# A change to a kernel

A Trainium2 kernel in raw Bass. Each change is traced through the code before it is run; then its result is given, and at the end why.

## The inputs

The reference program's inputs, by name, type and shape:

~~~text
x: float32 [64, 64, 128]
ctx_1024: float32 [64, 64, 128]
itok_BxS2_0_2047: int32 [64, 64]
mask_BxSxS2_bf1: bool [64, 64, 64]
g_xattn: float32 [4]
g_ffn: float32 [4]
L0_xattn_Wq: float32 [128, 128]
L0_xattn_bq: float32 [128]
L0_xattn_Wk: float32 [128, 128]
L0_xattn_bk: float32 [128]
L0_xattn_Wv: float32 [128, 128]
L0_xattn_bv: float32 [128]
L0_xattn_Wo: float32 [128, 128]
L0_xattn_bo: float32 [128]
L0_ffn_w_gate: int32 [384, 128]
L0_ffn_w_up: int32 [384, 128]
L0_ffn_w_down: int32 [128, 384]
L1_xattn_Wk: float32 [128, 128]
L1_xattn_bk: float32 [128]
L1_xattn_Wq: float32 [128, 128]
L1_xattn_bq: float32 [128]
L1_xattn_Wv: float32 [128, 128]
L1_xattn_bv: float32 [128]
L1_xattn_Wo: float32 [128, 128]
L1_xattn_bo: float32 [128]
L1_ffn_router_w: float32 [128, 8]
L1_ffn_router_b: float32 [8]
L1_ffn_w1: float32 [8, 128, 256]
L1_ffn_w2: float32 [8, 128, 256]
L1_ffn_w3: float32 [8, 256, 128]
L2_xattn_W_q: float32 [128, 128]
L2_xattn_b_q: float32 [128]
L2_xattn_W_k: float32 [128, 128]
L2_xattn_b_k: float32 [128]
L2_xattn_W_v: float32 [128, 128]
L2_xattn_b_v: float32 [128]
L2_xattn_W_o: float32 [128, 128]
L2_xattn_b_o: float32 [128]
L2_ffn_w_fc: float32 [512, 128]
L2_ffn_b_fc: float32 [512]
L2_ffn_w_proj: float32 [128, 512]
L2_ffn_b_proj: float32 [128]
L3_xattn_Wq: float32 [128, 128]
L3_xattn_bq: float32 [128]
L3_xattn_Wk: float32 [128, 128]
L3_xattn_bk: float32 [128]
L3_xattn_Wv: float32 [128, 128]
L3_xattn_bv: float32 [128]
L3_xattn_Wo: float32 [128, 128]
L3_xattn_bo: float32 [128]
L3_ffn_gate_w: float32 [512, 128]
L3_ffn_up_w: float32 [512, 128]
L3_ffn_down_w: float32 [128, 512]
L3_ffn_s_in: float32 [1]
L3_ffn_s_in_down: float32 [1]
~~~

## The kernel

This version passes the check below. Parts that the changes do not touch are left out, as marked.

~~~python
from contextlib import ExitStack
import concourse.bass as bass
from concourse import mybir
F32 = mybir.dt.float32
BF16 = mybir.dt.bfloat16
I32 = mybir.dt.int32
U32 = mybir.dt.uint32
U8 = mybir.dt.uint8
ALU = mybir.AluOpType
ACT = mybir.ActivationFunctionType
AX = mybir.AxisListType
P = 128
B, S, D = 64, 64, 128
T = B * S // P
NS = 2
IT = T // NS
H, HD = 16, 8
RG, NP = 4, 8
VW = HD + 1
SCALE = HD ** -0.5
MASKED = 2.0 ** 100
F0, F0C = 384, 3
E, CAP, EH = 8, 1024, 256
HALF = CAP // 2
SLOTS = E * CAP
F2 = 512
Q32, Q16 = 32, 16
XW, QW = NS * D, NS * (D + F2)
QMAX = 3 * F2
EXPONENT = 0x7F800000
STAGES = 8
LN_AFTER = {0: 0, 1: 1, 2: 2, 4: 3, 5: 4, 6: 5}
C_ID, C_TRI, C_ONE, C_DUP, C_CAUSAL = 0, 128, 256, 384, 512
C_PAR, C_PAIR, C_REV, C_EPS, C_HALF = 576, 593, 580, 588, 590
C_SIX = 591
C_END = 601
def flamingo(nc, x_d, ctx_d, mask_d, gx_d, gf_d, attn_d, f0_d, moe_d, f2_d, f3_d, const_d, out_d):
    def attention_order(eng, half):
        def peeled(t):
            half(t % NS, *((t + d) // NS if 0 <= t + d < T else None for d in (0, 4, 3, 1, -1, -2, -3)))
        for t in range(4):
            peeled(t)
        with eng.Fori(0, IT - 4) as j:
            half(0, j + 2, j + 4, j + 3, j + 2, j + 1, j + 1, j)
            half(1, j + 2, j + 4, j + 4, j + 3, j + 2, j + 1, j + 1)
        for t in range(T - 4, T + 3):
            peeled(t)
    def ffn_order(eng, half):
        half(0, 0, None, None, None, None)
        half(1, 0, 0, None, None, None)
        half(0, 1, 0, 0, None, None)
        half(1, 1, 1, 0, 0, None)
        with eng.Fori(0, IT - 2) as j:
            half(0, j + 2, j + 1, j + 1, j, j)
            half(1, j + 2, j + 2, j + 1, j + 1, j)
        half(0, None, IT - 1, IT - 1, IT - 2, IT - 2)
        half(1, None, None, IT - 1, IT - 1, IT - 2)
        half(0, None, None, None, IT - 1, IT - 1)
        half(1, None, None, None, None, IT - 1)
    def pair_order(eng, step):
        step(0, 0, None, None, None)
        step(1, 1, None, 0, None)
        step(2, 2, 0, 1, None)
        with eng.Fori(0, IT - 3) as j:
            step(j + 3, j + 3, j + 1, j + 2, j)
        step(IT, None, IT - 2, IT - 1, IT - 3)
        step(IT + 1, None, IT - 1, None, IT - 2)
        step(IT + 2, None, None, None, IT - 1)
    with ExitStack() as stack:
        def sb(name, shape, dt=F32):
            return stack.enter_context(nc.sbuf_tensor(name, shape, dt))
        def sem(name):
            return stack.enter_context(nc.semaphore(name))
        def sems(name):
            return [sem(f"{name}{s}") for s in range(NS)]
        slots_d = [nc.dram_tensor(f"slots{k}", [SLOTS, D], F32, kind="Internal").ap() for k in range(2)]
        eo_d = nc.dram_tensor("expert_out", [SLOTS, D], F32, kind="Internal").ap()
# ... lines 78 to 85 left out
        six, twelve = cst[:, C_SIX:C_SIX + 1], cst[:, C_SIX + 1:C_SIX + 2]
# ... lines 87 to 146 left out
        hT_both = sb("hT", [P, NS, 2, HALF])
        zero = hT_both[:, :, :, :].rearrange("p s c n -> p (s c n)")
        q_in = zero[:, 0:QW]
        q_r = sb("q_r", [P, QMAX])
        q_m = sb("q_m", [P, QMAX])
        bst_all = q_m[:, 0:T * 6]
        q_out = sb("q_out", [P, QW], BF16)
        kT = [a[:, 0:NP * P].rearrange("d (p k) -> d p k", p=NP) for a in (q_r, q_m)]
        q_s = sb("q_s", [P, 4, QMAX // Q16])
        gs_w = sb("gs_w", [P, QMAX // Q16])
        gscale = sb("gscale", [P, QW // Q16])
        xq = [q_out[:, s * D:(s + 1) * D] for s in range(NS)]
        hq = [q_out[:, XW + s * F2:XW + (s + 1) * F2] for s in range(NS)]
        hid_in = [q_in[:, XW + s * F2:XW + (s + 1) * F2] for s in range(NS)]
        sc_all = sb("sc_all", [P, T * E])
        r_a = sb("r_a", [P, T * E])
        oh = sb("oh", [P, 2, T * E])
        m_k = sb("m_k", [P, 2, T])
        r_k = sb("r_k", [P, 2, T])
# ... lines 166 to 175 left out
        hT = [hT_both[:, s, :, :] for s in range(NS)]
# ... lines 177 to 179 left out
        ps = stack.enter_context(nc.psum_tensor("ps", [P, 8, 512], F32))
        def bank(s, n):
            return ps[:, 4 * s + n, :]
        def bank_b(s, n):
            return ps[:, 4 * s + n, :].bitcast(BF16)
# ... lines 185 to 194 left out
        xn_ready, xnT_psum, xnT_ready, y_ready, x_done = (sems(n) for n in ("xn_ready", "xnT_psum", "xnT_ready", "y_ready", "x_done"))
# ... lines 196 to 201 left out
        h_psum, hid_ready, hqT_psum, hqT_ready = (sems(n) for n in ("h_psum", "hid_ready", "hqT_psum", "hqT_ready"))
        quant_step, quotients, clip_step, clipped, q_ready = (sems(n) for n in (
            "quant_step", "quotients", "clip_step", "clipped", "q_ready"))
# ... lines 205 to 243 left out
            def load_weights(p, e):
                for n in range(2):
                    sp.dma_start(ew[p][:, n, :], moe_d[2 + n].rearrange("e d h -> d e h")[:, bass.ds(e, 1), :].rearrange("d e h -> d (e h)")
                                 ).then_inc(ew_in[p], 16)
                sp.dma_start(ew[p][:, 2, :].rearrange("p (c d) -> p c d", d=D),
                             moe_d[4].rearrange("e (c p) d -> p (e c) d", p=P)[:, bass.ds(2 * e, 2), :]).then_inc(ew_in[p], 16)
            def load_slots(s, e):
                for k in range(2):
                    sp.dma_start(ga[s][k].rearrange("p (c d) -> p c d", d=D),
                                 slots_d[k].rearrange("(n p) d -> p n d", p=P)[:, bass.ds(8 * e + 4 * s, 4), :]).then_inc(slots_in[s], 16)
            def store_eo(s, e):
                sp.wait_ge(eo_ready[s], e + 2)
                sp.dma_start(eo_d.rearrange("(n p) d -> p n d", p=P)[:, bass.ds(8 * e + 4 * s, 4), :],
                             eo_sb[:, bass.ds((2 * e + s) * HALF, HALF)].rearrange("p (c d) -> p c d", d=D)).then_inc(eo_stored[s], 16)
# ... lines 258 to 262 left out
            def expert(e, p, more_slots, more_weights):
                if more_slots:
                    for s in range(NS):
                        sp.wait_ge(gT_psum[s], e + 1)
                        load_slots(s, e + 1)
                if more_weights:
                    for s in range(NS):
                        sp.wait_ge(eo_psum[s], e + 1)
                    load_weights(p, e + 2)
                for s in range(NS):
                    store_eo(s, e)
# ... lines 274 to 286 left out
        def _(pe):
# ... lines 288 to 310 left out
            def turn_xn(k, i, s):
                pe.wait_ge(xn_ready[s], IT * k + i + 1)
                nc.tensor.transpose(bank(s, 0)[:, 0:P], xn[s][:, :], ident).then_inc(xnT_psum[s], 1)
            def attention(l):
                k = 2 * l
                def half(x, new, fetch, further, ahead, other, old, oldest):
                    y = 1 - x
                    if old is not None:
                        pe.wait_ge(p_ready[x], IT * l + old + 1)
                    if new is not None:
                        turn_xn(k, new, x)
                        pe.wait_ge(ctxt_ready[x], IT * l + new + 1)
                        nc.tensor.matmul(bank(x, 1)[:, 0:P], wk[l][:, :], ctxt[x][:, :, 0, :], start=True, stop=True).then_inc(k_psum[x], 1)
                    if old is not None:
                        for b in range(2):
                            for r in range(RG):
                                heads = vbd[x][:, b * H * VW + r * 4 * VW:b * H * VW + (r + 1) * 4 * VW].rearrange("p (a h w) -> p a h w", a=2, h=2)
                                dst = bank(x, 2)[b * S:(b + 1) * S, r * 4 * VW:(r + 1) * 4 * VW].rearrange("p (a h w) -> p a h w", a=2, h=2)
                                probs = pr[x][:, b, r * P:(r + 1) * P].rearrange("p (q h) -> p h q", h=2)
                                for h2 in range(2):
                                    last = nc.tensor.matmul(dst[:, :, h2, :], probs[:, h2, :], heads[:, :, h2, :], start=True, stop=True,
                                                            skip_group_check=True)
                        last.then_inc(o_psum[x], 1)
                    if new is not None:
                        pe.wait_ge(xnT_ready[x], IT * k + new + 1)
                        for b in range(2):
                            twice = ctxt[x][:, b, :, :].rearrange("d r q -> d (r q)")
                            nc.tensor.matmul(bank(x, 0)[:, (2 + b) * P:(3 + b) * P], twice, wv[l][:, :], start=True, stop=True)
                        nc.tensor.matmul(bank(x, 0)[:, P:2 * P], wq[l][:, :], xnT[x][:, :], start=True, stop=True).then_inc(q_psum[x], 1)
                    if other is not None:
                        for b in range(2):
                            pe.wait_ge(sm_ready[y], 2 * (IT * l + other) + b + 1)
                            for r in range(RG):
                                c = b * 512 + r * P
                                last = nc.tensor.transpose(bank(y, b)[:, r * P:(r + 1) * P], sm[y][:, c:c + P], ident)
                        last.then_inc(smT_psum[y], 1)
                    if oldest is not None:
                        pe.wait_ge(x_done[y], IT * k + oldest + 1)
                    if old is not None:
                        pe.wait_ge(o_ready[x], IT * l + old + 1)
                        nc.tensor.transpose(bank(y, 3)[:, 0:P], o_sb[x][:, :], ident).then_inc(oT_psum[x], 1)
                    if new is not None:
                        if l == 1:
                            for b in range(2):
                                lowered = amask[:, bass.ds(((new * NS + x) * 2 + b) * S, S)].unsqueeze(1).broadcast_to([S, NP, S])
                                nc.tensor.matmul(bank(x, 2 + b), dup_b[:, :], lowered, start=True, stop=False)
                        pe.wait_ge(qbd_ready[x], IT * l + new + 1)
                        pe.wait_ge(k_ready[x], IT * l + new + 1)
                        for b in range(2):
                            nc.tensor.matmul(bank(x, 2 + b), qbd[x][:, b * S:(b + 1) * S, :].rearrange("d q h -> d (q h)"),
                                             kT[x][:, :, b * S:(b + 1) * S], start=(l != 1), stop=True).then_inc(s_psum[x], 1)
                    if old is not None:
                        pe.wait_ge(oT_ready[x], IT * l + old + 1)
                        nc.tensor.matmul(bank(y, 3)[:, P:2 * P], oT[x][:, :], wo[l][:, :], start=True, stop=True).then_inc(y_ready[x], 1)
                attention_order(pe, half)
# ... lines 366 to 385 left out
            def router(x, then, ahead, now, last_one, older):
                if ahead is not None:
                    turn_xn(3, ahead, 1 - x)
                if now is not None:
                    pe.wait_ge(xnT_ready[x], IT * 3 + now + 1)
                    pe.wait_ge(x_done[x], IT * 3 + now)
                    nc.tensor.matmul(bank(x, 3)[:, 0:E], xnT[x][:, :], rw[:, :], start=True, stop=False)
                    nc.tensor.matmul(bank(x, 3)[:, 0:E], one_row, rb[:, :], start=False, stop=True).then_inc(y_ready[x], 1)
# ... lines 394 to 434 left out
            def blockwise(k, wide, down):
                f = k // 7
                def step(c, x, h, px, ph):
                    if px is None and ph is None:
                        return
                    pe.wait_ge(q_ready[f], c)
                    for s in range(NS):
                        if px is not None:
                            last = nc.tensor.transpose(bank_b(s, 0)[:, 0:P], xq[s], ident_b[:, :])
                            last.then_inc(xnT_psum[s], 1)
                        if ph is not None:
                            for n in range(4):
                                last = nc.tensor.transpose(bank_b(s, 0)[:, P + n * P:P + (n + 1) * P], hq[s][:, n * P:(n + 1) * P], ident_b[:, :])
                            last.then_inc(hqT_psum[s], 1)
                    if px is not None:
                        for s in range(NS):
                            pe.wait_ge(xnT_ready[s], IT * k + px + 1)
                            if f == 0 and h is not None:
                                pe.wait_ge(hid_ready[s], h + 1)
                            for n, w in enumerate(wide):
                                last = nc.tensor.matmul(bank(s, 1 + n), xqT[s][:, :], wT[:, w, :], start=True, stop=(f == 1))
                            if f == 0:
                                last = nc.tensor.matmul(bank(s, 1), ones_b[0:3, :], bias3[:, 0:F2], start=False, stop=True)
                            last.then_inc(h_psum[s], 1)
                    if ph is not None:
                        for s in range(NS):
                            pe.wait_ge(hqT_ready[s], IT * f + ph + 1)
                            pe.wait_ge(x_done[s], IT * k + ph)
                            for n in range(4):
                                last = nc.tensor.matmul(bank(s, 3)[:, P:2 * P], hqT[s][:, n * P:(n + 1) * P], wT[:, down, n * P:(n + 1) * P],
                                                        start=(n == 0), stop=(n == 3 and f == 1))
                            if f == 0:
                                last = nc.tensor.matmul(bank(s, 3)[:, P:2 * P], ones_b[0:3, :], bias3[:, F2:F2 + D], start=False, stop=True)
                            last.then_inc(y_ready[s], 1)
                pair_order(pe, step)
# ... lines 470 to 473 left out
        def _(act):
            act.dma_start(g_sb[:, 0:4], gx_d.rearrange("(a n) -> a n", a=1).broadcast_to([P, 4])).then_inc(small_in, 16)
            act.dma_start(g_sb[:, 4:8], gf_d.rearrange("(a n) -> a n", a=1).broadcast_to([P, 4])).then_inc(small_in, 16)
            act.dma_start(rw[:, :], moe_d[0]).then_inc(small_in, 16)
            act.dma_start(rb[:, :], moe_d[1].rearrange("(a n) -> a n", a=1)).then_inc(small_in, 16)
            act.dma_start(brow[:, 0:F2], f2_d[1].rearrange("(a n) -> a n", a=1).broadcast_to([3, F2])).then_inc(small_in, 16)
            act.dma_start(brow[:, F2:F2 + D], f2_d[3].rearrange("(a n) -> a n", a=1).broadcast_to([3, D])).then_inc(small_in, 16)
            for n in range(2):
                act.dma_start(s_io[:, n:n + 1], f3_d[3 + n].rearrange("(a n) -> a n", a=1).broadcast_to([P, 1])).then_inc(small_in, 16)
            act.wait_ge(small_in, 16 * 8)
            nc.scalar.activation(tg[:, :], g_sb[:, :], ACT.Tanh).then_inc(act_prep, 1)
            for g in range(T // 4):
                act.wait_ge(ctxT_psum, g + 1)
                nc.scalar.activation(ctxT[:, 4 * g * P:4 * (g + 1) * P], ps[:, g % 2, :], ACT.Copy).then_inc(ctxT_ready, 1)
            def empty_xnT(k, i, s):
                act.wait_ge(xnT_psum[s], IT * k + i + 1)
                nc.scalar.activation(xnT[s][:, :], bank(s, 0)[:, 0:P], ACT.Copy).then_inc(xnT_ready[s], 1)
            def attention(l):
                k = 2 * l
                def half(x, new, fetch, further, ahead, other, old, oldest):
                    y = 1 - x
                    if new is not None:
                        empty_xnT(k, new, x)
                        act.wait_ge(k_psum[x], IT * l + new + 1)
                        for a in range(NP):
                            last = nc.scalar.activation(kT[x][:, a, :], bank(x, 1)[:, 0:P], ACT.Identity, scale=pair[:, a:a + 1], bias=bkp[l][:, a:a + 1])
                        last.then_inc(k_ready[x], 1)
                        if old is not None:
                            act.wait_ge(o_psum[x], IT * l + old + 1)
                        act.wait_ge(qbd_ready[x], IT * l + new + 1)
                        for a in range(2):
                            part = slice(a * S, (a + 1) * S)
                            dst = vbd[x][part, :].rearrange("p (r a h w) -> p a r h w", a=2, h=2, w=VW)[:, a, :, :, 0:HD]
                            src = bank(x, 0)[part, 2 * P:4 * P].rearrange("p (r a h w) -> p a r h w", a=2, h=2, w=HD)[:, a, :, :, :]
                            nc.scalar.activation(dst, src, ACT.Copy)
                    if other is not None:
                        act.wait_ge(smT_psum[y], IT * l + other + 1)
                        nc.scalar.activation(pr[y][:, :, :], ps[:, 4 * y:4 * y + 2, :], ACT.Exp, scale=SCALE).then_inc(p_ready[y], 1)
                    if old is not None:
                        act.wait_ge(oT_psum[x], IT * l + old + 1)
                        nc.scalar.activation(oT[x][:, :], bank(y, 3)[:, 0:P], ACT.Copy).then_inc(oT_ready[x], 1)
                attention_order(act, half)
            def load_table(func):
                nc.scalar.activation(g_sb[:, 0:1], tg[:, 0:1], func)
            act.wait_ge(dve_prep, 2)
            attention(0)
            def ffn0(x, then, ahead, now, last_one, older):
                if ahead is not None:
                    empty_xnT(1, ahead, 1 - x)
                if now is not None:
                    act.wait_ge(gu_psum[x], now + 1)
                    nc.scalar.activation(gate[x][:, 0:F0], bank(x, 1)[:, 0:F0], ACT.Silu, scale=1.0 / 127.0).then_inc(gate_ready[x], 1)
# ... lines 526 to 529 left out
            def router(x, then, ahead, now, last_one, older):
                if ahead is not None:
                    empty_xnT(3, ahead, 1 - x)
# ... lines 533 to 535 left out
            for n in range(5):
                act.wait_ge(wt_psum, n + 1)
                nc.scalar.activation(wT[:, n, :], bank_b(1, 2 + n % 2)[:, 0:F2], ACT.Copy).then_inc(wt_ready, 1)
            load_table(ACT.Gelu_apprx_tanh)
            with act.Fori(0, E) as e:
                for s in range(NS):
                    act.wait_ge(gT_psum[s], e + 1)
                    nc.scalar.activation(gT[s], bank(s, 0), ACT.Copy).then_inc(gT_ready[s], 1)
                for s in range(NS):
                    for c in range(2):
                        act.wait_ge(uv_psum[s], 2 * e + c + 1)
                        nc.scalar.activation(us[s][:, c, :], bank(s, (1, 3)[c]), ACT.Copy).then_inc(us_ready[s], 1)
                for s in range(NS):
                    for c in range(2):
# ... lines 550 to 553 left out
            def blockwise(k):
                f = k // 7
                def step(c, x, h, px, ph):
                    for s in range(NS):
                        if ph is not None:
                            act.wait_ge(hqT_psum[s], IT * f + ph + 1)
                        if px is not None:
                            act.wait_ge(xnT_psum[s], IT * k + px + 1)
                            nc.scalar.activation(xqT[s][:, :], bank_b(s, 0)[:, 0:P], ACT.Copy).then_inc(xnT_ready[s], 1)
                    for s in range(NS):
                        if ph is not None:
                            nc.scalar.activation(hqT[s][:, :], bank_b(s, 0)[:, P:P + F2], ACT.Copy).then_inc(hqT_ready[s], 1)
                    for s in range(NS):
                        if px is not None and f == 0:
                            act.wait_ge(quotients[f], c + 1)
                            act.wait_ge(h_psum[s], px + 1)
                            nc.scalar.activation(hid_in[s], bank(s, 1), ACT.Gelu).then_inc(hid_ready[s], 1)
                        if px is not None and f == 1:
                            act.wait_ge(h_psum[s], IT + px + 1)
                            nc.scalar.activation(gate[s][:, :], bank(s, 1), ACT.Silu, scale=unscale[:, 0:1]).then_inc(gate_ready[s], 1)
                    if f == 1 and (x is not None or h is not None):
                        r = q_r[:, 0 if x is not None else XW:QW if h is not None else XW]
                        act.wait_ge(quotients[f], c + 1)
                        nc.scalar.activation(r, r, ACT.Relu, scale=-1.0, bias=six).then_inc(clip_step[f], 1)
                        act.wait_ge(clip_step[f], c + 1)
                        nc.scalar.activation(r, r, ACT.Relu, scale=-1.0, bias=twelve).then_inc(clipped[f], 1)
                pair_order(act, step)
            load_table(ACT.Gelu)
            blockwise(5)
            load_table(ACT.Exp)
            attention(3)
            load_table(ACT.Silu)
            blockwise(7)
        @block.gpsimd
        def _(pool):
            nc.gpsimd.memset(zero, 0.0).then_inc(zero_set, 1)
            for s in range(NS):
                nc.gpsimd.memset(vbd[s][:, :], 0.0).then_inc(pool_prep, 1)
            pool.wait_ge(pool_prep, NS)
            for s in range(NS):
                for a in range(2):
                    v = vbd[s][a * S:(a + 1) * S, :].rearrange("p (r a h w) -> p a r h w", a=2, h=2, w=VW)
                    nc.gpsimd.memset(v[:, a, :, :, HD], 1.0).then_inc(pool_prep, 1)
            pool.wait_ge(pool_prep, 3 * NS)
            pool.wait_ge(mv0, 1)
            for part in (slice(0, 4), slice(4, T)):
                nc.gpsimd.tensor_tensor(rstd_all[:, part], mv_all[:, :].rearrange("p (t c) -> p c t", c=2)[:, 1, part],
                                        neg_half.broadcast_to([P, part.stop - part.start]), ALU.pow).then_inc(rstd_first, 1)
            pool.wait_ge(ctxT_ready, T // 4)
            def lay_context(s, t):
                src = ctxT[:, bass.ds(t * P, P)].rearrange("d (b q) -> d b q", b=2).unsqueeze(2).broadcast_to([D, 2, 2, S])
                nc.gpsimd.tensor_copy(ctxt[s][:, :, :, :], src).then_inc(ctxt_ready[s], 1)
            nc.gpsimd.tensor_copy(ctxT[:, T * P:(T + NS) * P], ctxT[:, 0:NS * P]).then_inc(pool_prep, 1)
            for s in range(NS):
                lay_context(s, s)
            pool.wait_ge(pool_prep, NS + 2 * NS + 1)
            def rstd(k, i, s):
                t = i * NS + s
                pool.wait_ge(mv_ready[s], IT * LN_AFTER[k] + i + 1)
                nc.gpsimd.tensor_tensor(rstd_all[:, bass.ds(t, 1)], mv_all[:, bass.ds(2 * t + 1, 1)], neg_half, ALU.pow).then_inc(rstd_ready[s], 1)
            def take_rows(s, i):
                t = i * NS + s
                nc.gpsimd.tensor_copy(row_now[s][:, :], row_g[:, :, bass.ds(t, 1)].rearrange("p k a -> p (k a)")).then_inc(row_ready[s], 1)
            def gather(s):
                for k in range(2):
                    nc.gpsimd.indirect_dma_start(
                        got[s][:, k, :], None, eo_d, bass.IndirectOffsetOnAxis(ap=row_now[s][:, k:k + 1].bitcast(U32), axis=0),
                        bounds_check=SLOTS - 1, oob_is_err=False).then_inc(got_in[s], 16)
            def mixed_rstd(s, i):
                pool.wait_ge(mixed[s], i + 1)
                t = i * NS + s
                nc.gpsimd.tensor_tensor(rstd_all[:, bass.ds(t, 1)], mv_all[:, bass.ds(2 * t + 1, 1)], neg_half, ALU.pow).then_inc(rstd_moe[s], 1)
            def attention(l):
                def half(x, new, fetch, further, ahead, other, old, oldest):
                    if l == 2 and fetch is not None:
                        take_rows(x, fetch)
                        pool.wait_ge(row_ready[x], fetch + 1)
                    if new is not None:
                        xt = x_sb[:, bass.ds((new * NS + x) * D, D)]
                        pool.wait_ge(xn_ready[x], IT * 2 * l + new + 1)
                        nc.gpsimd.tensor_tensor(xt, xt, y_bias_b[l][:, :], ALU.add).then_inc(x_biased[x], 1)
                        if l == 2 and fetch is not None:
                            gather(x)
                        pool.wait_ge(q_psum[x], IT * l + new + 1)
                        lay_context(x, new * NS + NS + x)
                    if l == 2 and further is not None:
                        mixed_rstd(1 - x, further)
                    if oldest is not None:
                        rstd(2 * l, oldest, 1 - x)
                def half_without_rstd(x, new, fetch, further, ahead, other, old, oldest):
                    half(x, new, fetch, further, ahead, other, old, None)
                attention_order(pool, half if 2 * l in LN_AFTER else half_without_rstd)
            pool.wait_ge(dve_prep, 2)
            attention(0)
            def after_ffn(k):
                def half(x, then, ahead, now, last_one, older):
                    if older is not None:
                        rstd(k, older, x)
                return half
            pool.wait_ge(mask_in, 16)
            causal = cst[0:S, C_CAUSAL:C_CAUSAL + S].unsqueeze(1).broadcast_to([S, B, S])
            mask3 = amask_f.rearrange("q (b k) -> q b k", k=S)
            nc.gpsimd.tensor_copy(amask_f, amask_u8[:, :]).then_inc(mask_ready, 1)
            pool.wait_ge(mask_ready, 1)
            nc.gpsimd.tensor_tensor(mask3, mask3, causal, ALU.mult).then_inc(mask_ready, 1)
            pool.wait_ge(mask_ready, 2)
            nc.gpsimd.tensor_scalar(amask[:, :], amask_f, -1.0, MASKED, ALU.add, ALU.mult).then_inc(mask_ready, 1)
            pool.wait_ge(mask_ready, 3)
            pool.wait_ge(wmax_ready, 1)
            nc.gpsimd.partition_all_reduce(w_amax[:, :], w_max[:, :], P, bass.bass_isa.ReduceOp.max).then_inc(wamax_ready, 1)
            pool.wait_ge(wamax_ready, 1)
            ffn_order(pool, after_ffn(1))
            attention(1)
            pool.wait_ge(rows_ready, 1)
            pool.wait_ge(xn_kept, T)
            pool.wait_ge(zero_done, 16 * 8)
            for k in range(2):
                for t in range(T):
# ... lines 672 to 674 left out
            with pool.Fori(0, E) as e:
                for s in range(NS):
                    pool.wait_ge(slots_in[s], 32 * (e + 1))
                    nc.gpsimd.tensor_tensor(gg[s][:, :], ga[s][0], ga[s][1], ALU.add).then_inc(g_ready[s], 1)
            for s in range(NS):
                pool.wait_ge(eo_stored[s], 16 * E)
            for s in range(NS):
                take_rows(s, 0)
                pool.wait_ge(row_ready[s], 1)
                gather(s)
            for s in range(NS):
                mixed_rstd(s, 0)
                take_rows(s, 1)
                pool.wait_ge(row_ready[s], 2)
                gather(s)
            mixed_rstd(0, 1)
            attention(2)
            def after_pair(c, x, h, px, ph):
                if ph is not None:
                    for s in range(NS):
                        rstd(5, ph, s)
            pair_order(pool, after_pair)
            attention(3)
        @block.vector
        def _(dve):
            v = nc.vector
            prep = [0]
            def then(ins):
                prep[0] += 1
                ins.then_inc(prep_step, 1)
                dve.wait_ge(prep_step, prep[0])
            dve.wait_ge(const_in, 16)
            v.tensor_copy(ident_b[:, :], ident)
# ... lines 708 to 710 left out
            STEP = 8
# ... lines 712 to 718 left out
            mv_pairs = mv_all[:, :].rearrange("p (t c) -> p t c", c=2)
            v.tensor_tensor(mv_pairs, mv_pairs, eps2.unsqueeze(1).broadcast_to([P, T, 2]), ALU.add).then_inc(mv0, 1)
            dve.wait_ge(w0_in, 48)
            v.tensor_copy(w_rawf[:, :, :, :].rearrange("p n c d -> p (n c d)"), w_raw[:, :, :, :].rearrange("p n c d -> p (n c d)")).then_inc(dve_prep, 1)
            def counted(sem, base):
                count = [0]
                def link(ins):
                    count[0] += 1
                    ins.then_inc(sem, 1)
                    dve.wait_ge(sem, base + count[0])
                return link
            def blocks(a, width):
                return a.rearrange("p (n w) -> p n w", w=width)
            def over(a, width):
                return a.unsqueeze(2).broadcast_to([P, a.shape[1], width])
            BLOCK_STEPS, BLOCK_WEIGHT_STEPS = 3, 4
            def block_exponents(src, c, link):
                link(v.tensor_reduce(c, blocks(src, Q32), AX.X, ALU.max, apply_absolute_value=True))
                link(v.tensor_scalar(c.bitcast(I32), c.bitcast(I32), EXPONENT, None, ALU.bitwise_and))
                link(v.tensor_scalar(c, c, 2.0 ** -126, None, ALU.max))
            def block_lift(src, r, c):
                return v.scalar_tensor_tensor(blocks(r, Q32), over(c, Q32), 1.5 * 2.0 ** 20, blocks(src, Q32), ALU.mult, ALU.add)
            def block_lower(r, dst, c):
                return v.scalar_tensor_tensor(blocks(dst, Q32), over(c, Q32), -1.5 * 2.0 ** 20, blocks(r, Q32), ALU.mult, ALU.add)
            FP4_STEPS, FP4_WEIGHT_STEPS = 14, 16
            def fp4_scales(nb, gs, link):
                sc, c, sc8, inv = (q_s[:, n, nb] for n in range(4))
                link(v.scalar_tensor_tensor(sc, sc, 1.0 / 6.0, gs, ALU.mult, ALU.mult))
                link(v.tensor_scalar(sc, sc, 448.0, None, ALU.min))
                link(v.tensor_scalar(c.bitcast(I32), sc.bitcast(I32), EXPONENT, None, ALU.bitwise_and))
                link(v.tensor_scalar(c, c, 2.0 ** -6, None, ALU.max))
                link(v.scalar_tensor_tensor(sc, c, 1.5 * 2.0 ** 20, sc, ALU.mult, ALU.add))
                link(v.scalar_tensor_tensor(sc8, c, -1.5 * 2.0 ** 20, sc, ALU.mult, ALU.add))
                link(v.tensor_scalar(inv, sc8, 2.0 ** -9, None, ALU.max))
                link(v.reciprocal(inv, inv))
                link(v.scalar_tensor_tensor(inv, inv, 1.0 + 2.0 ** -22, gs, ALU.mult, ALU.mult))
            def fp4_quotients(src, r, m, inv, link):
                link(v.tensor_tensor(blocks(r, Q16), blocks(src, Q16), over(inv, Q16), ALU.mult))
                link(v.tensor_scalar(m.bitcast(I32), r.bitcast(I32), EXPONENT, None, ALU.bitwise_and))
                link(v.tensor_scalar(m, m, 1.0, None, ALU.max))
                link(v.scalar_tensor_tensor(r, m, 1.5 * 2.0 ** 22, r, ALU.mult, ALU.add))
            def fp4_round(r, m):
                return v.scalar_tensor_tensor(r, m, -1.5 * 2.0 ** 22, r, ALU.mult, ALU.add)
            dve.wait_ge(act_prep, 1)
            v.tensor_scalar(tg0_127[:, :], tg[:, 4:5], 1.0 / 127.0, None, ALU.mult)
            dve.wait_ge(pe_prep, 2)
            dve.wait_ge(attn_in, 16 * 32)
            for l in range(4):
                v.tensor_tensor(y_bias[l][:, :], ps[0:1, 2, l * D:(l + 1) * D], bo[l][:, :], ALU.add).then_inc(y_bias_ready, 1)
                v.tensor_scalar(bkp[l][:, :], pair, bk[l][:, :], None, ALU.mult)
            dve.wait_ge(pe_prep, 3)
# ... lines 770 to 775 left out
            def norm(k, i, s, to=None):
                t = i * NS + s
                if k == 0:
                    dve.wait_ge(rstd_first, 1 if isinstance(t, int) and t < 4 else 2)
                elif k == 4:
                    dve.wait_ge(rstd_moe[s], i + 1)
                else:
                    dve.wait_ge(rstd_ready[s], IT * LN_AFTER[k - 1] + i + 1)
                mean, rs = mv_all[:, bass.ds(2 * t, 1)], rstd_all[:, bass.ds(t, 1)]
                v.tensor_scalar(xn[s][:, :] if to is None else to, x_sb[:, bass.ds(t * D, D)], mean, rs, ALU.subtract, ALU.mult).then_inc(xn_ready[s], 1)
                if k == 3:
                    v.tensor_scalar(xn_all[:, bass.ds(t * D, D)], x_sb[:, bass.ds(t * D, D)], mean, rs, ALU.subtract, ALU.mult).then_inc(xn_kept, 1)
            def residual(k, i, s, gain, through):
                t = i * NS + s
                xt = x_sb[:, bass.ds(t * D, D)]
                dve.wait_ge(y_ready[s], IT * k + i + 1)
                v.scalar_tensor_tensor(xt, bank(through, 3)[:, P:2 * P], gain, xt, ALU.mult, ALU.add).then_inc(x_done[s], 1)
            def moments(*tiles):
                dve.drain()
                for buf, t, _, _, _ in tiles:
                    v.bn_stats(bst[buf][:, :], x_sb[:, bass.ds(t * D, D)])
                dve.drain()
                for buf, t, aggr, n, _ in tiles:
                    v.bn_aggr(mv[buf][:, :], bst[buf][:, :]).then_inc(aggr, 1)
                for buf, t, aggr, n, done in tiles:
                    dve.wait_ge(aggr, n)
                    v.tensor_tensor(mv_all[:, bass.ds(2 * t, 2)], mv[buf][:, :], eps2, ALU.add).then_inc(done, 1)
            def after_stage(k, i, s):
                return (s, i * NS + s, aggr_ready[s], IT * LN_AFTER[k] + i + 1, mv_ready[s])
            def after_mix(i, s):
                return (1 - s, i * NS + s, mix_aggr[s], i + 1, mixed[s])
            def statistics(k, i, s):
                if k in LN_AFTER:
                    moments(after_stage(k, i, s))
            def mix(s, i, choice):
                t = i * NS + s
                xt = x_sb[:, bass.ds(t * D, D)]
                if choice == 0:
                    dve.wait_ge(got_in[s], 32 * (i + 1))
                else:
                    dve.wait_ge(mix_step[s], 2 * i + 1)
                v.scalar_tensor_tensor(xt, got[s][:, choice, :], gk[:, choice, bass.ds(t, 1)], xt, ALU.mult, ALU.add).then_inc(mix_step[s], 1)
            def attention(l):
                k = 2 * l
                def half(x, new, fetch, further, ahead, other, old, oldest):
                    y = 1 - x
                    if oldest is not None:
                        dve.wait_ge(x_biased[y], IT * l + oldest + 1)
                        residual(k, oldest, y, tg[:, l:l + 1], x)
                    if old is not None:
                        n = IT * l + old + 1
                        dve.wait_ge(o_psum[x], n)
                        o3 = bank(x, 2)[:, 0:H * VW].rearrange("p (h w) -> p h w", w=VW)
                        v.reciprocal(rden[x][:, :], o3[:, :, HD]).then_inc(rden_ready[x], 1)
                        dve.wait_ge(rden_ready[x], n)
                        v.tensor_tensor(o_sb[x][:, :].rearrange("p (h w) -> p h w", w=HD), o3[:, :, 0:HD],
                                        rden[x][:, :].unsqueeze(2).broadcast_to([P, H, HD]), ALU.mult).then_inc(o_ready[x], 1)
                    if new is not None:
                        dve.wait_ge(q_psum[x], IT * l + new + 1)
                        v.scalar_tensor_tensor(qbd[x][:, :, :], bank(x, 0)[:, P:2 * P].unsqueeze(2).broadcast_to([D, P, 2]), bq[l][:, :],
                                               parity.unsqueeze(1).broadcast_to([D, P, 2]), ALU.add, ALU.mult).then_inc(qbd_ready[x], 1)
                    mixes = l == 2 and further is not None
                    if mixes:
                        mix(y, further, 0)
                    if ahead is not None:
                        norm(k, ahead, y)
                    if mixes:
                        mix(y, further, 1)
                    if oldest is not None and mixes:
                        moments(after_stage(k, oldest, y), after_mix(further, y))
                    elif mixes:
                        moments(after_mix(further, y))
                    elif oldest is not None:
                        statistics(k, oldest, y)
                    if new is not None:
                        for b in range(2):
                            n = 2 * (IT * l + new) + b + 1
                            heads = slice(b * NP, (b + 1) * NP)
                            sc = bank(x, 2 + b).rearrange("p (g k) -> p g k", k=S)
                            dve.wait_ge(s_psum[x], n)
                            v.tensor_reduce(rowmax[x][:, heads], sc, AX.X, ALU.max).then_inc(rowmax_ready[x], 1)
                            dve.wait_ge(rowmax_ready[x], n)
                            v.tensor_tensor(sm[x][:, b * 512:(b + 1) * 512].rearrange("p (g k) -> p g k", k=S), sc,
                                            rowmax[x][:, heads].unsqueeze(2).broadcast_to([P, NP, S]), ALU.subtract).then_inc(sm_ready[x], 1)
                norm(k, 0, 0)
                attention_order(dve, half)
# ... lines 862 to 879 left out
            def router(x, then, ahead, now, last_one, older):
                y = 1 - x
                if last_one is not None:
                    dve.wait_ge(y_ready[y], IT * 3 + last_one + 1)
                    v.tensor_copy(sc_all[:, bass.ds((last_one * NS + y) * E, E)], bank(y, 3)[:, 0:E]).then_inc(x_done[y], 1)
                if then is not None:
                    if now is not None:
                        dve.wait_ge(xnT_psum[x], IT * 3 + now + 1)
                    norm(3, then, x)
# ... lines 889 to 892 left out
            def link(ins):
                steps[0] += 1
                ins.then_inc(route_step, 1)
                dve.wait_ge(route_step, steps[0])
            def te(a):
                return a.rearrange("p (t e) -> p t e", e=E)
            def over_e(a):
                return a.unsqueeze(2).broadcast_to([P, T, E])
# ... lines 901 to 940 left out
            link(v.tensor_tensor(valid[:, :, :], valid[:, :, :], gk[:, :, :], ALU.mult))
            v.tensor_tensor(wx[:, :], valid[:, 0, :], valid[:, 1, :], ALU.add).then_inc(rows_ready, 1)
            dve.wait_ge(rows_ready, 1)
            with dve.Fori(0, IT) as i:
# ... lines 945 to 952 left out
            link(block_lift(w2, q_r[:, 0:2 * F2], c))
            block_lower(q_r[:, 0:2 * F2], w_q[:, 0:2, :].rearrange("p n d -> p (n d)"), c).then_inc(wq_ready, 1)
            dve.wait_ge(wamax_ready, 1)
            then(v.reciprocal(s_w[:, :], w_amax[:, :]))
            then(v.tensor_scalar(s_w[:, :], s_w[:, :], 448.0 * 6.0, None, ALU.mult))
            nb = slice(0, QMAX // Q16)
            w3, w3_q = (a[:, 2:5, :].rearrange("p n d -> p (n d)") for a in (w_blk, w_q))
            link = counted(quant_step[1], 0)
            dve.wait_ge(wq_ready, 1)
            then(v.tensor_copy(blocks(gs_w[:, :], F2 // Q16), over(s_w[:, :], F2 // Q16)))
            link(v.tensor_reduce(q_s[:, 0, nb], blocks(w3, Q16), AX.X, ALU.max, apply_absolute_value=True))
            fp4_scales(nb, gs_w[:, :], link)
            fp4_quotients(w3, q_r[:, :], q_m[:, :], q_s[:, 3, nb], link)
            link(fp4_round(q_r[:, :], q_m[:, :]))
            link(v.tensor_scalar(q_r[:, :], q_r[:, :], 6.0, -6.0, ALU.min, ALU.max))
            v.tensor_tensor(blocks(w3_q, Q16), blocks(q_r[:, :], Q16), over(q_s[:, 2, nb], Q16), ALU.mult).then_inc(wq_ready, 1)
            v.tensor_copy(gscale[:, 0:XW // Q16], s_io[:, 0:1].broadcast_to([P, XW // Q16]))
            v.tensor_copy(gscale[:, XW // Q16:], s_io[:, 1:2].broadcast_to([P, (QW - XW) // Q16]))
            then(v.tensor_scalar(unscale[:, 0:2], s_w[:, 0:2], s_io[:, 0:1], None, ALU.mult))
            then(v.tensor_scalar(unscale[:, 2:3], s_w[:, 2:3], s_io[:, 1:2], None, ALU.mult))
            then(v.reciprocal(unscale[:, :], unscale[:, :]))
            then(v.tensor_scalar(unscale[:, 2:3], unscale[:, 2:3], tg[:, 7:8], None, ALU.mult))
# ... lines 975 to 992 left out
            for s, i in ((0, 0), (1, 0), (0, 1)):
                mix(s, i, 0)
                mix(s, i, 1)
                moments(after_mix(i, s))
            attention(2)
            def ffn2(c, x, h, px, ph):
                span = slice(0 if x is not None else XW, QW if h is not None else XW)
                for s in range(NS):
                    if x is not None:
                        norm(5, x, s, q_in[:, s * D:(s + 1) * D])
                        dve.wait_ge(xn_ready[s], IT * 5 + x + 1)
                    if h is not None:
                        dve.wait_ge(hid_ready[s], h + 1)
                if x is not None or h is not None:
                    link = counted(quant_step[0], BLOCK_WEIGHT_STEPS + BLOCK_STEPS * c)
                    src, e = q_in[:, span], q_s[:, 0, span.start // Q32:span.stop // Q32]
                    block_exponents(src, e, link)
                    block_lift(src, q_r[:, span], e).then_inc(quotients[0], 1)
                    dve.wait_ge(quotients[0], c + 1)
                    if ph is not None:
                        dve.wait_ge(hqT_psum[NS - 1], ph + 1)
                    elif px is not None:
                        dve.wait_ge(xnT_psum[NS - 1], IT * 5 + px + 1)
                    block_lower(q_r[:, span], q_out[:, span], e).then_inc(q_ready[0], 1)
                if ph is not None:
                    for s in range(NS):
                        residual(5, ph, s, tg[:, 6:7], s)
                    moments(*(after_stage(5, ph, s) for s in range(NS)))
            pair_order(dve, ffn2)
            attention(3)
            def ffn3(c, x, h, px, ph):
                span = slice(0 if x is not None else XW, QW if h is not None else XW)
                nb = slice(span.start // Q16, span.stop // Q16)
# ... lines 1026 to 1029 left out
                        dve.wait_ge(xn_ready[s], IT * 7 + x + 1)
                if h is not None:
                    for s in range(NS):
                        dve.wait_ge(gate_ready[s], IT + h + 1)
                        v.scalar_tensor_tensor(hid_in[s], bank(s, 2), unscale[:, 1:2], gate[s][:, :], ALU.mult, ALU.mult).then_inc(hid_ready[s], 1)
                        dve.wait_ge(hid_ready[s], IT + h + 1)
                if quantises:
                    link = counted(quant_step[1], FP4_WEIGHT_STEPS + FP4_STEPS * c)
                    link(v.tensor_reduce(q_s[:, 0, nb], blocks(q_in[:, span], Q16), AX.X, ALU.max, apply_absolute_value=True))
                if px is not None or ph is not None:
                    before = slice(0 if px is not None else XW, QW if ph is not None else XW)
                    dve.wait_ge(clipped[1], c)
                    v.scalar_tensor_tensor(blocks(q_out[:, before], Q16), blocks(q_r[:, before], Q16), 6.0,
                                           over(q_s[:, 2, before.start // Q16:before.stop // Q16], Q16), ALU.subtract, ALU.mult).then_inc(q_ready[1], 1)
                if quantises:
                    fp4_scales(nb, gscale[:, nb], link)
                    fp4_quotients(q_in[:, span], q_r[:, span], q_m[:, span], q_s[:, 3, nb], link)
                    fp4_round(q_r[:, span], q_m[:, span]).then_inc(quotients[1], 1)
                if ph is not None:
                    for s in range(NS):
                        residual(7, ph, s, unscale[:, 2:3], s)
            pair_order(dve, ffn3)
_ATTN = [[f"L{l}_xattn_{n}" for n in (
    ("W_q", "W_k", "W_v", "W_o", "b_q", "b_k", "b_v", "b_o") if l == 2 else ("Wq", "Wk", "Wv", "Wo", "bq", "bk", "bv", "bo"))]
    for l in range(4)]
_F0 = ["L0_ffn_w_gate", "L0_ffn_w_up", "L0_ffn_w_down"]
_MOE = ["L1_ffn_router_w", "L1_ffn_router_b", "L1_ffn_w1", "L1_ffn_w2", "L1_ffn_w3"]
_F2 = ["L2_ffn_w_fc", "L2_ffn_b_fc", "L2_ffn_w_proj", "L2_ffn_b_proj"]
_F3 = ["L3_ffn_gate_w", "L3_ffn_up_w", "L3_ffn_down_w", "L3_ffn_s_in", "L3_ffn_s_in_down"]
_OUT = (64, 64, 128)
# ... lines 1060 to 1075 left out
def kernel(**inputs):
# ... lines 1077 to 1081 left out
    def give(name, a):
        a = np.ascontiguousarray(a)
        if a.dtype == np.bool_:
            a = a.view(np.uint8)
        arrays[f"in_{name}"] = a
        return nc.dram_tensor(f"in_{name}", a.shape, mybir.dt.from_np(a.dtype), kind="ExternalInput").ap()
    def group(names):
        return [give(n, inputs[n]) for n in names]
# ... lines 1090 to 1093 left out
    out = nc.dram_tensor("out", _OUT, F32, kind="ExternalOutput").ap()
# ... lines 1095 to 1098 left out
~~~

## The check

Each version is built for the chip and then run in the instruction-level simulator with its race detector on. The run must end, and the outputs must be finite and agree with the reference within bounds. A version can fail by a data race, a semaphore race, a deadlock, NaN or inf, wrong values, a read of memory that it has not written, or a refusal by the build. The simulator fills memory that was never written with NaN and refuses most reads of bytes that still belong to an earlier tile.

## Change 1, to the kernel above

~~~diff
--- before.py
+++ after.py
@@ -153,6 +153,7 @@
         q_out = sb("q_out", [P, QW], BF16)
         kT = [a[:, 0:NP * P].rearrange("d (p k) -> d p k", p=NP) for a in (q_r, q_m)]
         q_s = sb("q_s", [P, 4, QMAX // Q16])
+        q_scale = sb("q_scale", [P, QW // Q16])
         gs_w = sb("gs_w", [P, QMAX // Q16])
         gscale = sb("gscale", [P, QW // Q16])
         xq = [q_out[:, s * D:(s + 1) * D] for s in range(NS)]
@@ -449,8 +450,8 @@
                     if px is not None:
                         for s in range(NS):
                             pe.wait_ge(xnT_ready[s], IT * k + px + 1)
-                            if f == 0 and h is not None:
-                                pe.wait_ge(hid_ready[s], h + 1)
+                            if h is not None:
+                                pe.wait_ge(hid_ready[s], IT * f + h + 1)
                             for n, w in enumerate(wide):
                                 last = nc.tensor.matmul(bank(s, 1 + n), xqT[s][:, :], wT[:, w, :], start=True, stop=(f == 1))
                             if f == 0:
@@ -572,11 +573,15 @@
                             act.wait_ge(h_psum[s], IT + px + 1)
                             nc.scalar.activation(gate[s][:, :], bank(s, 1), ACT.Silu, scale=unscale[:, 0:1]).then_inc(gate_ready[s], 1)
                     if f == 1 and (x is not None or h is not None):
-                        r = q_r[:, 0 if x is not None else XW:QW if h is not None else XW]
+                        span = slice(0 if x is not None else XW, QW if h is not None else XW)
+                        nb, r = slice(span.start // Q16, span.stop // Q16), q_r[:, span]
                         act.wait_ge(quotients[f], c + 1)
+                        nc.scalar.activation(q_scale[:, nb], q_s[:, 2, nb], ACT.Copy).then_inc(clip_step[f], 1)
                         nc.scalar.activation(r, r, ACT.Relu, scale=-1.0, bias=six).then_inc(clip_step[f], 1)
-                        act.wait_ge(clip_step[f], c + 1)
-                        nc.scalar.activation(r, r, ACT.Relu, scale=-1.0, bias=twelve).then_inc(clipped[f], 1)
+                        act.wait_ge(clip_step[f], 3 * c + 2)
+                        nc.scalar.activation(r, r, ACT.Relu, scale=-1.0, bias=twelve).then_inc(clip_step[f], 1)
+                        act.wait_ge(clip_step[f], 3 * c + 3)
+                        nc.scalar.activation(q_m[:, span], r, ACT.Copy, bias=-6.0).then_inc(clipped[f], 1)
                 pair_order(act, step)
             load_table(ACT.Gelu)
             blockwise(5)
@@ -689,12 +694,29 @@
                 gather(s)
             mixed_rstd(0, 1)
             attention(2)
-            def after_pair(c, x, h, px, ph):
+            def over_blocks(k, c, x, h, px, ph, ready, width, src, factor, op):
+                f = k // 7
+                span = slice(0 if x is not None else XW, QW if h is not None else XW)
+                pool.wait_ge(ready[f], c + 1)
                 if ph is not None:
+                    pool.wait_ge(hqT_psum[NS - 1], IT * f + ph + 1)
+                elif px is not None:
+                    pool.wait_ge(xnT_psum[NS - 1], IT * k + px + 1)
+                n = (span.stop - span.start) // width
+                nc.gpsimd.tensor_tensor(q_out[:, span].rearrange("p (n w) -> p n w", w=width), src[:, span].rearrange("p (n w) -> p n w", w=width),
+                                        factor[:, span.start // width:span.stop // width].unsqueeze(2).broadcast_to([P, n, width]), op).then_inc(q_ready[f], 1)
+            def lower_blocks(c, x, h, px, ph):
+                if x is not None or h is not None:
+                    over_blocks(5, c, x, h, px, ph, quotients, Q32, q_r, q_s[:, 1, :], ALU.add)
+                if ph is not None:
                     for s in range(NS):
                         rstd(5, ph, s)
-            pair_order(pool, after_pair)
+            def scale_quotients(c, x, h, px, ph):
+                if x is not None or h is not None:
+                    over_blocks(7, c, x, h, px, ph, clipped, Q16, q_m, q_scale, ALU.mult)
+            pair_order(pool, lower_blocks)
             attention(3)
+            pair_order(pool, scale_quotients)
         @block.vector
         def _(dve):
             v = nc.vector
@@ -752,8 +774,9 @@
                 link(v.tensor_scalar(inv, sc8, 2.0 ** -9, None, ALU.max))
                 link(v.reciprocal(inv, inv))
                 link(v.scalar_tensor_tensor(inv, inv, 1.0 + 2.0 ** -22, gs, ALU.mult, ALU.mult))
-            def fp4_quotients(src, r, m, inv, link):
+            def fp4_quotients(src, r, inv, link):
                 link(v.tensor_tensor(blocks(r, Q16), blocks(src, Q16), over(inv, Q16), ALU.mult))
+            def fp4_lift(r, m, link):
                 link(v.tensor_scalar(m.bitcast(I32), r.bitcast(I32), EXPONENT, None, ALU.bitwise_and))
                 link(v.tensor_scalar(m, m, 1.0, None, ALU.max))
                 link(v.scalar_tensor_tensor(r, m, 1.5 * 2.0 ** 22, r, ALU.mult, ALU.add))
@@ -962,7 +985,8 @@
             then(v.tensor_copy(blocks(gs_w[:, :], F2 // Q16), over(s_w[:, :], F2 // Q16)))
             link(v.tensor_reduce(q_s[:, 0, nb], blocks(w3, Q16), AX.X, ALU.max, apply_absolute_value=True))
             fp4_scales(nb, gs_w[:, :], link)
-            fp4_quotients(w3, q_r[:, :], q_m[:, :], q_s[:, 3, nb], link)
+            fp4_quotients(w3, q_r[:, :], q_s[:, 3, nb], link)
+            fp4_lift(q_r[:, :], q_m[:, :], link)
             link(fp4_round(q_r[:, :], q_m[:, :]))
             link(v.tensor_scalar(q_r[:, :], q_r[:, :], 6.0, -6.0, ALU.min, ALU.max))
             v.tensor_tensor(blocks(w3_q, Q16), blocks(q_r[:, :], Q16), over(q_s[:, 2, nb], Q16), ALU.mult).then_inc(wq_ready, 1)
@@ -999,21 +1023,20 @@
                 span = slice(0 if x is not None else XW, QW if h is not None else XW)
                 for s in range(NS):
                     if x is not None:
+                        if px is not None:
+                            dve.wait_ge(quotients[0], c)
                         norm(5, x, s, q_in[:, s * D:(s + 1) * D])
                         dve.wait_ge(xn_ready[s], IT * 5 + x + 1)
                     if h is not None:
                         dve.wait_ge(hid_ready[s], h + 1)
                 if x is not None or h is not None:
-                    link = counted(quant_step[0], BLOCK_WEIGHT_STEPS + BLOCK_STEPS * c)
+                    link = counted(quant_step[0], BLOCK_WEIGHT_STEPS + (BLOCK_STEPS + 1) * c)
                     src, e = q_in[:, span], q_s[:, 0, span.start // Q32:span.stop // Q32]
                     block_exponents(src, e, link)
+                    if px is not None or ph is not None:
+                        dve.wait_ge(q_ready[0], c)
+                    link(v.tensor_scalar(q_s[:, 1, span.start // Q32:span.stop // Q32], e, -1.5 * 2.0 ** 20, None, ALU.mult))
                     block_lift(src, q_r[:, span], e).then_inc(quotients[0], 1)
-                    dve.wait_ge(quotients[0], c + 1)
-                    if ph is not None:
-                        dve.wait_ge(hqT_psum[NS - 1], ph + 1)
-                    elif px is not None:
-                        dve.wait_ge(xnT_psum[NS - 1], IT * 5 + px + 1)
-                    block_lower(q_r[:, span], q_out[:, span], e).then_inc(q_ready[0], 1)
                 if ph is not None:
                     for s in range(NS):
                         residual(5, ph, s, tg[:, 6:7], s)
@@ -1036,14 +1059,14 @@
                 if quantises:
                     link = counted(quant_step[1], FP4_WEIGHT_STEPS + FP4_STEPS * c)
                     link(v.tensor_reduce(q_s[:, 0, nb], blocks(q_in[:, span], Q16), AX.X, ALU.max, apply_absolute_value=True))
-                if px is not None or ph is not None:
-                    before = slice(0 if px is not None else XW, QW if ph is not None else XW)
-                    dve.wait_ge(clipped[1], c)
-                    v.scalar_tensor_tensor(blocks(q_out[:, before], Q16), blocks(q_r[:, before], Q16), 6.0,
-                                           over(q_s[:, 2, before.start // Q16:before.stop // Q16], Q16), ALU.subtract, ALU.mult).then_inc(q_ready[1], 1)
                 if quantises:
+                    if px is not None or ph is not None:
+                        dve.wait_ge(clipped[1], c)
                     fp4_scales(nb, gscale[:, nb], link)
-                    fp4_quotients(q_in[:, span], q_r[:, span], q_m[:, span], q_s[:, 3, nb], link)
+                    fp4_quotients(q_in[:, span], q_r[:, span], q_s[:, 3, nb], link)
+                    if px is not None or ph is not None:
+                        dve.wait_ge(q_ready[1], c)
+                    fp4_lift(q_r[:, span], q_m[:, span], link)
                     fp4_round(q_r[:, span], q_m[:, span]).then_inc(quotients[1], 1)
                 if ph is not None:
                     for s in range(NS):
~~~

### Trace

1. Hunks in order.
- New SBUF tensor `q_scale` [128, 80] F32.
- PE `blockwise`: the `hid_ready` wait now covers f=1, value `IT * f + h + 1`.
- ACT f=1: a Copy from `q_s[:, 2]` to `q_scale`, `clip_step` counted in threes, a last Copy with bias -6 into `q_m`.
- Pool: `lower_blocks` and `scale_quotients` write `q_out` and raise `q_ready`.
- `fp4_quotients` is split, its last three links becoming `fp4_lift`; the weight call is adapted.
- `ffn2`: a `quotients` wait before norm, a link writing `q_s[:, 1]`, `block_lower` dropped.
- `ffn3`: the `before` product dropped; waits on `clipped` and `q_ready` moved.

2. Constants: T=32, IT=16, XW=256, QW=1280. `pair_order` gives c=0 (x=0), c=1 (x=1, px=0), c=2 (x=2, h=0, px=1), c=j+3 (x=j+3, h=j+1, px=j+2, ph=j), c=16 (h=14, px=15, ph=13), c=17 (h=15, ph=14), c=18 (ph=15). Quantisation runs for c=0..17, 18 times. `QW // Q16` = 80 fits `q_scale`; Q32 gives 40 columns of the 96 in `q_s`. The new tensor costs 320 bytes per partition; the full total is in left-out lines.

3. Do the DVE link counts still match? `ffn2` has three links in `block_exponents` plus one for `q_s[:, 1]`: four, matching `(BLOCK_STEPS + 1) * c`. FP4: reduce 1, scales 9, quotients 1, lift 3, total 14 = `FP4_STEPS`. Weights add round and clamp: 16 = `FP4_WEIGHT_STEPS`. All agree.

4. `ffn2`, `q_r` and `q_s[:, 1]`. At c=1 Pool may still be reading both from c=0. DVE runs `dve.wait_ge(q_ready[0], c)` before the link that writes `q_s[:, 1]` and before `block_lift`. Pool has raised `q_ready` once per quantisation, so value c means Pool's step c-1 is finished. At c=17, ph=14 keeps the condition true. In the other direction, Pool waits `quotients[0] >= c + 1`, raised by the lift; the `q_s[:, 1]` write was awaited by its link before that.

5. Does dropping DVE's `quotients[0] >= c+1` wait expose `q_in` or `e`? With x present, c>=1 has px, and `dve.wait_ge(quotients[0], c)` precedes norm, so the last lift has read `q_in` and `q_s[:, 0]`. At c=16 x is None. There `hid_ready[s] >= 15` is awaited; ACT raised it at its step 15 after `act.wait_ge(quotients[f], c + 1)` = 16. At c=17 the same chain gives 17. The reduce that overwrites `q_s[:, 0]` therefore follows the lift's completion.

6. `q_out` against PE. PE step c waits `q_ready[f] >= c`, then transposes px and ph. Pool step c overwrites `q_out` after `hqT_psum[1] >= IT*f+ph+1`, or `xnT_psum[1]` when ph is None (c=1, 2). That increment sits on the last transpose of the step, and the Trainium skill's TensorE page says matmuls end in program order, so all earlier transposes have read. At c=0 of f=1, `clipped[1]` descends from DVE work after `ffn2`, whose last residual needed PE's step 18; no older reader remains.

7. Arithmetic in f=0. The old result was c·(-1.5·2^20) + r. Now `q_s[:, 1]` holds c·(-1.5·2^20), exact because c is a power of two, and Pool adds it to r. Same value in BF16. The operands are all SBUF, so the GpSimd ban on PSUM is respected.

8. ACT counts in f=1. Each step raises `clip_step` by Copy, Relu, Relu. The wait `3 * c + 2` needs Copy and first Relu: c=0 wants 2, c=1 wants 5, c=17 wants 53. The wait `3 * c + 3` holds the last Copy until the second Relu is complete. Increments are all ACT's own, so no foreign increment can meet them. Values: relu(6-r), then relu(12-v), is clip(r,-6,6)+6; bias -6 gives clip(r). Pool multiplies by the saved `sc8`, as the old `(q_r - 6) * q_s[:, 2]`. A Copy with immediate bias fits the activation form out = func(scale·in + bias); the printed lines contain no earlier use of it, so a small builder risk stays.

9. Buffers in f=1. `q_s[:, 2]`: next step's `fp4_scales` follows `clipped[1] >= c`, whose last Copy waited for the `q_scale` Copy too. The reduce ahead of that wait writes only `q_s[:, 0]`, which ACT does not read. `q_r`: its last ACT reader is the Copy into `q_m`, covered by the same `clipped`. `q_m`: Pool reads it; `dve.wait_ge(q_ready[1], c)` precedes `fp4_lift`. `q_scale`: ACT writes it after `quotients[1] >= c+1`, raised by `fp4_round`, behind that `q_ready` wait. Pool sees both new buffers through `clipped >= c + 1`. First read of `q_scale` at c=0 uses columns 0..15, written by c=0's Copy.

10. PSUM banks, since `q_ready >= c` now speaks of step c-1. Formerly PE's wait also proved that DVE had read `bank(s, 2)` in step c. The new wait `hid_ready[s] >= 16 + h + 1` stands before the matmuls into banks 1 and 2. At c=2, h=0: value 17, raised by DVE's read of bank 2 and `gate`, itself after `gate_ready`, so ACT's read of bank 1 is covered. f=0 leaves 16 increments per side, so 17 is the right first value. Bank 0: PE waited `xnT_ready` and `hqT_ready` in step c-1, so ACT's copies are finished before new transposes.

11. `kT` aliases `q_r` and `q_m`; can ACT's `attention(3)` overwrite `q_r` while Pool reads it? ACT needs xnT_psum for norm(6, 0, 0). DVE issues that norm after residual(5, 15), whose `y_ready` needed PE's step 18 with `q_ready[0] >= 18`. Pool's last lowering is therefore complete.

12. Is there a wait cycle? f=0 step c: DVE needs Pool c-1 and ACT c-1; PE needs Pool c-1, ACT c-1 for h, and ACT's step-c evacuations; Pool needs DVE's lift c and PE's transposes c, then `rstd(5, ph)` needs residual c. Residual c needs PE c, which never asks for Pool c. f=1: PE c needs DVE's hid c, which needs gate from ACT c-1; ACT's Silu c needs PE c; ACT's clip needs DVE c; Pool c needs that clip. DVE c needs only Pool and ACT c-1 before `quotients`. Step 18 needs `q_ready` 18, which c=17 supplies. Pool enters `scale_quotients` after its `attention(3)`, which waits for nothing in `ffn3`. No cycle.

13. Left-out lines of `ffn3` (1026-1029) hold `quantises` and the norm loop; they are not changed. The riskiest new access is PE's matmul into `bank(s, 2)` against DVE's read, now closed by `pe.wait_ge(hid_ready[s], IT * f + h + 1)`. No printed line yields a fault. Residual doubt lies in the biased Copy and in SBUF space. The forecast is a pass.

Verdict before the run: it passes the check (chance of passing: 87 in 100).

### Result

The version passed the check.

## Why change 1 passed

A near version failed with a data race:

~~~text
RaceCondition: Single-core race (core 0)
WRITE(hT) without proper synchronization with prior op READ(hT) which is DVE instruction #1855, but this WRITE is only synchronized with DVE instructions through #1854.
Prior Instruction I-7000 : DVE TensorScalarPtr wait:S[quant_step0]>=8 out=[dt.float32@q_r_set:[[1536, 128], [1, 256]]] in=[dt.float32@q_s_set:[[384, 128], [1, 8], [0, 32]], 1572864, dt.float32@hT_set:[[2048, 128], [1, 256]]] op0=AluOpType.mult reverse0=False op1=AluOpType.add reverse1=False apply_transpose=False is_tensor_scalar_addr=False is_scalar_tensor_tensor=True is_tensor_tensor_scan=False negate_second_output=False  update:S[quotients0]++1
[cut]
~~~

From that version to this one:

~~~diff
--- before.py
+++ after.py
@@ -451,6 +451,6 @@
                         for s in range(NS):
                             pe.wait_ge(xnT_ready[s], IT * k + px + 1)
-                            if f == 0 and h is not None:
-                                pe.wait_ge(hid_ready[s], h + 1)
+                            if h is not None:
+                                pe.wait_ge(hid_ready[s], IT * f + h + 1)
                             for n, w in enumerate(wide):
                                 last = nc.tensor.matmul(bank(s, 1 + n), xqT[s][:, :], wT[:, w, :], start=True, stop=(f == 1))
@@ -1024,4 +1024,6 @@
                 for s in range(NS):
                     if x is not None:
+                        if px is not None:
+                            dve.wait_ge(quotients[0], c)
                         norm(5, x, s, q_in[:, s * D:(s + 1) * D])
                         dve.wait_ge(xn_ready[s], IT * 5 + x + 1)
~~~

The easiest break was in `ffn2`. The change drops DVE's `dve.wait_ge(quotients[0], c + 1)`, which stood before the lowering. It also held the next step's `norm` writes to `q_in` until `block_lift` had finished reading them. `q_in` is part of the `hT` tensor.

In this version `dve.wait_ge(quotients[0], c)` stands before `norm` whenever `px` is present. At c=1 it asks for 1, the increment of c=0's lift.

The near version lacked this wait. Its message names the earlier reader: I-7000 waits `quant_step0` >= 8, which is 4 + 4 links, so c=0. It reads 256 columns of `hT` and raises `quotients0`. The later write is synchronized only through #1854, while the reader is #1855. The writer is not named; it is likely `norm(5, 1, 0, ...)`. The rule comes from the message: here a write must be synchronized with the earlier DVE read of the same bytes, even though the writer is likely a DVE instruction too.

Steps without `x` are covered too. At c=16 the `hid_ready` wait for 15 comes from ACT after `quotients` 16; at c=17 it is 16, after 17.

On a chip. No chip run of this version is shown, and a pass in the simulator leaves that open.

The trace in hindsight. One detail is false: step 1 says that the `q_ready` wait in `ffn3` moved, but the diff removes no such wait, so it is new; the other steps hold. Step 5 decided it: it asked what dropping the `quotients` wait exposes and closed `q_in` with the line the near run lacked. Step 13 ranked bank 2 as the riskiest access instead; the printed message is about `hT`, so no run shown tests that PSUM hazard by itself. The pass settles, for the build and simulator, the doubts about the biased `ACT.Copy` and SBUF space. Step 12's "needs only Pool and ACT c-1" for `ffn3` rests partly on left-out lines; the run ended, so no deadlock was met.

To carry over. When a change moves work from DVE to another engine and drops DVE's wait on its own completion, check which later DVE writes, here the next step's `norm` into `q_in`, that wait also ordered behind earlier DVE reads.
